# A change to a kernel

A Trainium2 kernel in raw Bass. Each change is traced through the code before it is run; then its result is given, and at the end why.

## The inputs

From the reference program:

~~~python
kernel_name = 'mk_pixart_resid_d4_seqx_r8_13fe7b'
~~~

The reference program's inputs, by name, type and shape:

~~~text
x: float32 [2, 512, 128]
ctx_1024: float32 [2, 77, 128]
condB_tau: float32 [2]
fside_BxS2_0: float32 [2, 77]
condB_pt: float32 [2]
_lenS2: int32 [2]
L0_xcond_Wq: float32 [128, 128]
L0_xcond_bq: float32 [128]
L0_xcond_Wk: float32 [128, 128]
L0_xcond_bk: float32 [128]
L0_xcond_Wv: float32 [128, 128]
L0_xcond_bv: float32 [128]
L0_xcond_Wo: float32 [128, 128]
L0_xcond_bo: float32 [128]
L0_ffn_Wr: float32 [128, 8]
L0_ffn_W1: float32 [8, 128, 512]
L0_ffn_b1: float32 [8, 512]
L0_ffn_W2: float32 [8, 512, 128]
L0_ffn_b2: float32 [8, 128]
L1_xcond_Wq: float32 [128, 128]
L1_xcond_bq: float32 [128]
L1_xcond_Wk: float32 [128, 128]
L1_xcond_bk: float32 [128]
L1_xcond_Wv: float32 [128, 128]
L1_xcond_bv: float32 [128]
L1_xcond_Wo: float32 [128, 128]
L1_xcond_bo: float32 [128]
L1_ffn_router_w: float32 [16, 128]
L1_ffn_gate_up_proj: float32 [16, 128, 256]
L1_ffn_down_proj: float32 [16, 128, 128]
L1_ffn_shared_gate_w: float32 [512, 128]
L1_ffn_shared_up_w: float32 [512, 128]
L1_ffn_shared_down_w: float32 [128, 512]
L2_xcond_W_a: float32 [128, 128]
L2_xcond_W_c: float32 [128, 256]
L2_ffn_sg: float32 [352, 128]
L2_ffn_su: float32 [352, 128]
L2_ffn_sd: float32 [128, 352]
L2_ffn_rg: float32 [7, 352, 128]
L2_ffn_ru: float32 [7, 352, 128]
L2_ffn_rd: float32 [7, 128, 352]
L2_ffn_wr: float32 [7, 128]
L2_ffn_rb: float32 [7]
L3_xcond_Wq: float32 [128, 128]
L3_xcond_bq: float32 [128]
L3_xcond_Wk: float32 [128, 128]
L3_xcond_bk: float32 [128]
L3_xcond_Wv: float32 [128, 128]
L3_xcond_bv: float32 [128]
L3_xcond_Wo: float32 [128, 128]
L3_xcond_bo: float32 [128]
L3_ffn_wqkv: float32 [2, 128, 1536]
L3_ffn_q_scale: float32 [2, 64]
L3_ffn_k_scale: float32 [2, 64]
L3_ffn_wo: float32 [2, 512, 128]
L3_ffn_ln_g: float32 [2, 128]
L3_ffn_ln_b: float32 [2, 128]
L3_ffn_w1: float32 [2, 128, 682]
L3_ffn_b1: float32 [2, 682]
L3_ffn_w2: float32 [2, 341, 128]
L3_ffn_b2: float32 [2, 128]
~~~

## The kernel

This version passes the check below. Parts that the changes do not touch are left out, as marked.

~~~python
from contextlib import ExitStack
import numpy as np
import concourse.bass as bass
from concourse import mybir
F32 = mybir.dt.float32
F32R = mybir.dt.float32r
BF16 = mybir.dt.bfloat16
U32 = mybir.dt.uint32
I32 = mybir.dt.int32
ACT = mybir.ActivationFunctionType
ALU = mybir.AluOpType
AX = mybir.AxisListType
P = 128
B = 2
S = 512
T = B * S
NT = T // P
HT = NT // B
L = 77
EPS = 1e-5
H = 16
DK = P // H
G = 4
HG = H // G
GW = HG * L
NC = -(-H * L // P)
VW = H * (DK + 1)
VG = B * NC // 4
RING = 3
WMAX = 1088
UB = 4
LH = 8
LD = 64
INNER = LH * LD
WIN = 64
QK_SCALE = 8.0
DEPTH = 2
CH3 = 3
L3W = 3 * INNER + 4 * P + 2 * CH3 * P + CH3 * P
C_ID = 0
C_KM = C_ID + P
C_DM = C_KM + HG
C_VM = C_DM + 2
C_IO = C_VM + B * NC * H
C_SH = C_IO + L + 1
C_SE = C_SH + P
C_MS = C_SE + P
NCONST = C_MS + P + WIN
V_BQ = 0
V_BK = V_BQ + 3 * G
V_BV = V_BK + 3 * G
V_B1 = V_BV + 3
V_B2 = V_B1 + 32
V_LG = V_B2 + 8
V_LB = V_LG + DEPTH
# ... lines 56 to 58 left out
V_TAU = V_B23 + DEPTH
V_DEL = V_TAU + B * L
V_PT = V_DEL + B * L
V_RB = V_PT + B
V_QS = V_RB + 8
NVEC = V_QS + DEPTH * 4 * LD
NROW = 3 * P
MOE = ("gelu", "top1", "top2")
def moe_plan():
    plans = []
    first = 0
    for kind, experts, chunks in (("gelu", 8, 4), ("top1", 4 + 16, 1), ("top2", 8, 3)):
        units = [(e, b, c) for e in range(experts) for b in range(B) for c in range(chunks)]
        plans.append(dict(kind=kind, experts=experts, chunks=chunks, first=first, units=units))
        first += experts
    return plans, first
class Count:
    def __init__(self, engine, semaphore):
        self.engine, self.semaphore, self.value = engine, semaphore, 0
    def done(self, instruction):
        self.value += 1
        instruction.then_inc(self.semaphore, 1)
    def wait(self):
        self.engine.wait_ge(self.semaphore, self.value)
def build(nc, d, out, stages):
    plans, n_ring = moe_plan()
    ctx = ExitStack()
    with ctx:
        def sb(name, shape, dt=F32, where=None):
            return (where or ctx).enter_context(nc.sbuf_tensor(name, shape, dt))
        def sem(name):
            return ctx.enter_context(nc.semaphore(name))
        ps = ctx.enter_context(nc.psum_tensor("ps", [P, 8, S], F32))
        bank = [ps[:, i, :] for i in range(8)]
        x = sb("x", [P, NT, P])
        xn = sb("xn", [P, NT, P])
        x_hi = sb("x_hi", [P, T], F32R)
        x_lo = sb("x_lo", [P, T], F32R)
        cst = sb("cst", [P, NCONST])
        vec = sb("vec", [P, NVEC])
# ... lines 99 to 103 left out
        mhalf = sb("mhalf", [P, 16])
# ... lines 105 to 119 left out
        wq_hi = sb("wq_hi", [P, G * 96], F32R, early)
        wq_lo = sb("wq_lo", [P, G * 96], F32R, early)
# ... lines 122 to 143 left out
        att = ExitStack()
        qs = sb("qs", [P, G, T], F32R, att)
# ... lines 146 to 231 left out
        ATT_HEAD = (0, 2, 6)
        MOE_HEAD = (1, 3, 5)
# ... lines 234 to 236 left out
        n_ring = sum(p["experts"] for m, p in enumerate(plans) if ("moe", m) in order)
        WIDTH = (1024, 384, 1088)
        before = {st: 2 * n for n, st in enumerate(order)}
# ... lines 240 to 248 left out
        V_BANK = (0, 1, 2, 3, 7)
        v_stage = [ytmp[:, 0, :], ytmp[:, 1, :], gate[:, 0, :], gate[:, 1, :], gate[:, 2, :]]
        LAG = {"gelu": 2, "top1": 3, "top2": 2, "geglu": 2}
        def half(t, b):
            return t[:, b * S:(b + 1) * S]
        def tiles(b):
            return range(HT * b, HT * (b + 1))
        def first_of_group(kind, e, c):
            return c == 0 and (kind != "top1" or e in (0, 4))
        def last_of_group(kind, chunks, e, c):
            return c == chunks - 1 and (kind != "top1" or e in (3, 19))
        def group_of(kind, e, b):
            if kind == "top1":
                return (0 if e < 4 else 2) + b
            return 2 * e + b
        def rows_of(kind, c):
            return 96 if kind == "top2" and c == 2 else P
        def hid_cols(kind, c, up):
            if kind == "gelu":
                return c * P
            if kind == "top1":
                return up * P
            return up * 352 + c * P
        def out_cols(kind, c):
            return {"gelu": 512, "top1": 256, "top2": 704}[kind] + c * P
        def w3_parts(layer, c0, width):
            if layer == 1 and c0 >= 3 * INNER:
                w = slice(c0 - 3 * INNER, c0 - 3 * INNER + width)
                return w3b_hi[:, w], w3b_lo[:, w]
            return w3_hi[:, c0:c0 + width], w3_lo[:, c0:c0 + width]
        block = ctx.enter_context(nc.Block())
        @block.sync
        def _(sp):
            sp.dma_start(cst[:, :], d["consts"]).then_inc(s["ld_cst"], 16)
            sp.dma_start(x[:, :, :], d["x"]).then_inc(s["ld_x"], 16)
            sp.dma_start(vec[:, :], d["vec"]).then_inc(s["ld_cst"], 16)
            sp.dma_start(ctxT[:, :], d["ctxT"]).then_inc(s["ld_ctx"], 16)
            sp.dma_start(aw[:, 0, :], d["aw"][:, 0, :]).then_inc(s["ld_aw"], 16)
            sp.dma_start(ctx_rep[:, :, :], d["ctx_rep"]).then_inc(s["ld_ctx"], 16)
            sp.dma_start(rows[:, :], d["rows"]).then_inc(s["ld_ctx"], 16)
            sp.dma_start(rw[:, :], d["rw"]).then_inc(s["ld_rw"], 16)
            sp.dma_start(aw[:, 1:3, :], d["aw"][:, 1:3, :]).then_inc(s["ld_aw_more"], 16)
            sp.dma_start(l2w[:, :], d["l2w"]).then_inc(s["ld_l2"], 16)
            sp.dma_start(ctx_n[:, :, :], d["ctx_n"]).then_inc(s["ld_l2"], 16)
            sp.dma_start(slen[:, :], d["slen"]).then_inc(s["ld_l2"], 16)
            for n in range(n_ring):
                if n >= RING:
                    sp.wait_ge(s["wlo_ready"], n - RING + 1)
                m = 0 if n < 8 else 1 if n < 28 else 2
                width = WIDTH[m]
                src = d["w" + str(m)][n - plans[m]["first"]]
                sp.dma_start(w_raw[:, n % RING, 0:width], src).then_inc(s_w[n % RING], 16)
            for layer in range(DEPTH):
                if ("loc", layer) not in order:
                    continue
                if layer == 0:
                    sp.wait_ge(s["wlo_ready"], n_ring)
                    sp.wait_ge(s["out_ps"], sum(n_units))
                else:
                    sp.wait_ge(s["w3lo_ready"], 2)
                sp.dma_start(w3_raw[:, 0:3 * INNER], d["w3"][layer, :, 0:3 * INNER]).then_inc(s["ld_w3"], 16)
                sp.dma_start(w3_raw[:, 3 * INNER:L3W], d["w3"][layer, :, 3 * INNER:L3W]).then_inc(s["ld_w3"], 16)
                if layer == 0:
                    sp.wait_ge(s["x_added"], before[("loc", 0)])
                    sp.dma_start(rope_raw[:, :, :, :], d["rope"]).then_inc(s["ld_rope"], 16)
            for b in range(B):
                sp.wait_ge(s["x_added"], 2 * len(order) - B + b + 1)
                sp.dma_start(out[:, 4 * b:4 * b + 4, :], x[:, 4 * b:4 * b + 4, :]).then_inc(s["stored"], 16)
            sp.wait_ge(s["stored"], 16 * B)
        @block.tensor
        def _(pe):
            def three(dst, a_h, a_l, b_h, b_l, start=True, stop=True):
                pe.matmul(dst, a_h, b_h, start=start, stop=False)
                pe.matmul(dst, a_l, b_h, start=False, stop=False)
                return pe.matmul(dst, a_h, b_l, start=False, stop=stop)
            def turn_x(ln, jx, b):
                pe.wait_ge(s["xn_ready"], 2 * ln + b + 1)
                for k, t in enumerate(tiles(b)):
                    last = pe.transpose(bank[6 + b][:, k * P:(k + 1) * P], xn[:, t, :], ident)
                last.then_inc(s["xT_ps"], 1)
            def head(ln, jx):
                for b in range(B):
                    turn_x(ln, jx, b)
            def attention(i):
                j = ATT_HEAD[i]
                if i == 0:
                    pe.wait_ge(s["ld_cst"], 32)
                    pe.wait_ge(s["ld_ctx"], 48)
                    pe.wait_ge(s["pool_set"], 2)
                else:
                    pe.wait_ge(s["x_added"], before[("att", i)])
                pe.wait_ge(s["ld_aw" if i == 0 else "ld_aw_more"], 16)
                for g in range(G):
                    pe.matmul(bank[4 + g // 3][0:96, (g % 3) * B * L:(g % 3 + 1) * B * L],
                              aw[:, i, 384 + 96 * g:480 + 96 * g], ctxT[:, :], start=True, stop=True)
                pe.matmul(bank[5][0:1, 2 * P:3 * P], vec[:, V_BV + i:V_BV + i + 1], aw[:, i, 896:1024],
                          start=True, stop=True).then_inc(s["k_ps"], 1)
                for vg in range(VG):
                    for q in range(4):
                        c = 4 * vg + q
                        last = pe.matmul(bank[V_BANK[vg]][:, q * P:(q + 1) * P],
                                         ctx_rep[:, c // NC, (c % NC) * P:(c % NC + 1) * P],
                                         aw[:, i, 768:896], start=True, stop=True)
                    last.then_inc(s["v_ps"], 1)
                pe.wait_ge(s["v_taken"], VG * (i + 1))
                head(j, j)
                pe.wait_ge(s["wsplit"], i + 1)
                for b in range(B):
                    pe.wait_ge(s["xlo_ready"], 2 * j + b + 1)
                    for g in range(G):
                        if b == 1:
                            pe.wait_ge(s["q_lo"], 8 * i + g + 1)
                        w = slice(96 * g, 96 * g + 96)
                        three(bank[g][0:96, :], wq_hi[:, w], wq_lo[:, w], half(x_hi, b), half(x_lo, b))\
                            .then_inc(s["q_ps"], 1)
                def scores(t):
                    pe.wait_ge(s["q_lo"], 8 * i + (8 if t >= HT or t == 0 else 4))
                    if t == 0:
                        pe.wait_ge(s["k_ready"], i + 1)
                        pe.wait_ge(s["pool_set"], 3 + i)
                    else:
                        pe.wait_ge(s["sub_done"], NT * i + t)
                    for g in range(G):
                        last = pe.matmul(bank[g][:, 0:GW], qs[:, g, t * P:(t + 1) * P], k_st[:, t // HT, g, :],
                                         start=True, stop=True)
                    last.then_inc(s["score_ps"], 1)
                def turn(t):
                    pe.wait_ge(s["exp_done"], NT * i + t + 1)
                    for k in range(3):
                        n = 3 * (NT * i + t) + k
                        if 3 * t + k >= 2:
                            pe.wait_ge(s["pt_ready"], n - 1)
                        for c in range(4 * k, min(4 * k + 4, NC)):
                            last = pe.transpose(bank[4 + n % 2][:, (c % 4) * P:(c % 4 + 1) * P],
                                                e_sb[:, t % 2, c * P:(c + 1) * P], ident)
                        last.then_inc(s["pt_ps"], 1)
                def values(t):
                    pe.wait_ge(s["pt_ready"], 3 * (NT * i + t) + 3)
                    if t == 0:
                        pe.wait_ge(s["v_ready"], VG * (i + 1))
                    if t > 0:
                        pe.wait_ge(s["on_ready"], NT * i + t)
                    for c in range(NC):
                        last = pe.matmul(bank[7][:, 0:VW], pT[:, t % 2, c * P:(c + 1) * P],
                                         v_bd[:, (t // HT) * NC + c, :, :].rearrange("p h d -> p (h d)"),
                                         start=(c == 0), stop=(c == NC - 1))
                    last.then_inc(s["pv_ps"], 1)
                def turn_out(b):
                    pe.wait_ge(s["on_ready"], NT * i + HT * b + HT)
                    if b == 1:
                        pe.wait_ge(s["x_added"], before[("att", i)] + 1)
                    for k, t in enumerate(tiles(b)):
                        last = pe.transpose(bank[6][:, k * P:(k + 1) * P], on[:, t, :], ident)
                    last.then_inc(s["oT_ps"], 1)
                def project(b):
                    pe.wait_ge(s["oT_lo_ready"], 2 * i + b + 1)
                    pe.wait_ge(s["brow_ready"], i + 1)
                    for k in range(HT):
                        c = slice(k * P, (k + 1) * P)
                        pe.matmul(bank[6][:, c], ones[:, :], brow[:, :], start=True, stop=False)
                        last = three(bank[6][:, c], oT_hi[:, c], oT_lo[:, c], wo_hi[:, :], wo_lo[:, :], start=False)
                    last.then_inc(s["ao_ps"], 1)
                scores(0)
                for t in range(NT):
                    if t + 1 < NT:
                        scores(t + 1)
                    turn(t)
                    values(t)
                    if t == 4:
                        turn_out(0)
                    if t == 5:
                        project(0)
                turn_out(1)
                project(1)
            def feed_forward(kind, m, jx, units, chunks, hid_w, out_w):
                lag, ub, gb = LAG[kind], unit_base[m], group_base[m]
                for n in range(len(units) + lag):
                    if n < len(units):
                        e, b, c = units[n]
# ... lines 428 to 439 left out
                        for up in range(1 if kind == "gelu" else 2):
                            h, lo = hid_w(e, c, up)
                            last = three(bank[2 + 2 * (n % 3) + up][0:r, :], h, lo, half(x_hi, b), half(x_lo, b))
                        last.then_inc(s["hid_ps"], 1)
                    if n == 2 and kind != "geglu":
# ... lines 445 to 478 left out
                def hid_w(e, c, up):
                    slot, c0 = (p["first"] + e) % RING, hid_cols(kind, c, up)
                    w = slice(c0, c0 + rows_of(kind, c))
                    return w_hi[:, slot, w], w_lo[:, slot, w]
                def out_w(e, c, r):
                    slot, c0 = (p["first"] + e) % RING, out_cols(kind, c)
                    return w_hi[0:r, slot, c0:c0 + P], w_lo[0:r, slot, c0:c0 + P]
# ... lines 486 to 526 left out
            def local(layer):
# ... lines 528 to 537 left out
                def proj(t, what):
                    c = slice(t * P, (t + 1) * P)
                    if what == 0:
                        pe.wait_ge(s["xlo_ready"], 2 * ja + (2 if t >= HT or t == 0 else 1))
                        pe.wait_ge(s["w3lo_ready"], 2 * layer + 1)
                        if t > 0:
# ... lines 544 to 553 left out
                def turn_qk(t, what):
                    if what == 0:
                        pe.wait_ge(s["qk_ready"], n0 + t + 1)
                    if 2 * t + what > 0:
                        pe.wait_ge(s["qkT_ready"], 2 * (n0 + t) + what)
                    if what == 0 and t > 2:
                        pe.wait_ge(s["olo_ready"], n0 + t - 2)
                    for c in range(4):
                        last = pe.transpose(bank[5][:, c * P:(c + 1) * P], qk[:, t % 2, what, c * P:(c + 1) * P], ident)
                    last.then_inc(s["qkT_ps"], 1)
# ... lines 564 to 577 left out
                def turn_p(q):
                    t, pair = divmod(q, 4)
                    g = 4 * n0 + q
                    pe.wait_ge(s["p3_ready"], g + 1)
                    if q >= 2:
                        pe.wait_ge(s["pT3_odd" if q % 2 else "pT3_even"], g // 2)
                    for hh in range(2):
                        for blk in range(0 if t % HT else 1, 2):
                            k = 2 * hh + blk
                            last = pe.transpose(bank[2 + q % 2][:, k * P:(k + 1) * P],
                                                p3[:, q % 2, hh, blk * P:(blk + 1) * P], ident)
                    last.then_inc(s["pT3_ps"], 1)
# ... lines 590 to 604 left out
                def turn_o(t):
                    pe.wait_ge(s["on3_ready"], n0 + t + 1)
                    pe.wait_ge(s["qkT_ready"], 2 * (n0 + min(t + 2, NT - 1)) + 2)
                    if t > 0:
                        pe.wait_ge(s["olo_ready"], n0 + t)
                    for c in range(4):
                        last = pe.transpose(bank[5][:, c * P:(c + 1) * P], on3[:, t % 2, c * P:(c + 1) * P], ident)
                    last.then_inc(s["o3_ps"], 1)
                def out3(t):
                    pe.wait_ge(s["olo_ready"], n0 + t + 1)
                    pe.wait_ge(s["w3lo_ready"], 2 * layer + 2)
                    pe.wait_ge(s["kr_ready"], n0 + min(t + 4, NT))
                    if t > 0:
                        pe.wait_ge(s["x3_added"], n0 + t)
                    for c in range(4):
                        cc = slice(c * P, (c + 1) * P)
                        last = three(bank[7][:, 0:P], o_hi[:, t % 2, cc], o_lo[:, t % 2, cc],
                                     *w3_parts(layer, 3 * INNER + c * P, P), start=(c == 0), stop=(c == 3))
                    last.then_inc(s["o3_out"], 1)
                def shift(b):
                    pe.wait_ge(s["x3_added"], n0 + HT * (b + 1))
                    if b == 0:
                        pe.wait_ge(s["v3_ready"], n0 + NT)
                    pe.matmul(bank[6 + b][:, 0:HT * 64], cst[:, C_SH:C_SH + P], x[:, HT * b:HT * b + HT, 64:P],
                              start=True, stop=False)
                    pe.matmul(bank[6 + b][:, 64:HT * 64], cst[:, C_SE:C_SE + P], x[:, HT * b:HT * b + HT - 1, 64:P],
                              start=False, stop=True).then_inc(s["shift_ps"], 1)
                pe.wait_ge(s["pool_set"], 6)
                for what in range(3):
                    proj(0, what)
# ... lines 635 to 669 left out
                def hid_w(e, c, up):
                    return w3_parts(layer, 4 * INNER + ((1 - up) * CH3 + c) * P, P)
                def out_w(e, c, r):
                    return w3_parts(layer, 4 * INNER + (2 * CH3 + c) * P, P)
# ... lines 674 to 679 left out
            for what, i in order:
                {"att": attention, "moe": routed, "l2x": lambda i: l2_attention(), "loc": local}[what](i)
        @block.scalar
        def _(act):
            step = Count(act, s["act_step"])
            def split_w(n):
                m = 0 if n < 8 else 1 if n < 28 else 2
                act.wait_ge(s_w[n % RING], 16 * (n // RING + 1))
                if n >= RING:
                    act.wait_ge(s["out_ps"], units_through[n - RING])
                act.activation(w_hi[:, n % RING, 0:WIDTH[m]], w_raw[:, n % RING, 0:WIDTH[m]], ACT.Copy)\
                    .then_inc(s["whi_ready"], 1)
            def head(jx):
                for b in range(B):
                    act.wait_ge(s["xT_ps"], 2 * jx + b + 1)
                    act.activation(half(x_hi, b), bank[6 + b], ACT.Copy).then_inc(s["xhi_ready"], 1)
            def split_w3(layer, part):
                w = (slice(0, 3 * INNER), slice(3 * INNER, L3W))[part]
                act.wait_ge(s["ld_w3"], 32 * (layer + 1))
                act.activation(w3_parts(layer, w.start, w.stop - w.start)[0], w3_raw[:, w], ACT.Copy)\
                    .then_inc(s["w3hi_ready"], 1)
            def attention(i):
                for vg in range(VG):
                    act.wait_ge(s["v_ps"], VG * i + vg + 1)
                    act.activation(v_stage[vg], bank[V_BANK[vg]], ACT.Copy).then_inc(s["v_taken"], 1)
                head(ATT_HEAD[i])
                for n in range(2 * G):
                    b, g = divmod(n, G)
                    act.wait_ge(s["q_ps"], 8 * i + n + 1)
                    if n == 0:
                        act.wait_ge(s["pool_set"], 3 + i)
                    act.activation(half(qs[0:96, g, :], b), bank[g][0:96, :], ACT.Identity,
                                   bias=vec[0:96, V_BQ + G * i + g:V_BQ + G * i + g + 1]).then_inc(s["q_hi"], 1)
                def out_hi(b):
                    act.wait_ge(s["oT_ps"], 2 * i + b + 1)
                    if b == 1:
                        act.wait_ge(s["ao_ps"], 2 * i + 1)
                    act.activation(oT_hi[:, :], bank[6], ACT.Copy).then_inc(s["oT_hi_ready"], 1)
                for t in range(NT):
                    act.wait_ge(s["sub_done"], NT * i + t + 1)
                    act.activation(e_sb[:, t % 2, 0:H * L], e_sb[:, t % 2, 0:H * L], ACT.Exp).then_inc(s["exp_done"], 1)
                    if t == 5:
                        out_hi(0)
                    if i == 2 and t in (2, 3) and ("loc", 0) in order:
                        split_w3(0, t - 2)
                    if t >= 2:
                        act.wait_ge(s["pv_ps"], NT * i + t - 1)
                    for k in range(3):
                        n = 3 * (NT * i + t) + k
                        w = min(4, NC - 4 * k) * P
                        act.wait_ge(s["pt_ps"], n + 1)
                        act.activation(pT[:, t % 2, 4 * k * P:4 * k * P + w], bank[4 + n % 2][:, 0:w], ACT.Copy)\
                            .then_inc(s["pt_ready"], 1)
                out_hi(1)
            def take_h(layer, b):
                jf = 8 + 2 * layer
                act.wait_ge(s["xT_ps"], 2 * jf + b + 1)
                act.activation(ytmp[:, b, :], bank[6 + b], ACT.Identity, bias=vec[:, V_LB + layer:V_LB + layer + 1],
                               scale=vec[:, V_LG + layer:V_LG + layer + 1]).then_inc(s["hF_ready"], 1)
                act.wait_ge(s["hF_ready"], 2 * layer + b + 1)
                act.activation(half(x_hi, b), ytmp[:, b, :], ACT.Copy).then_inc(s["xhi_ready"], 1)
            def feed_forward(kind, m, units):
                ub, pb = unit_base[m], prod_base[m]
                for n in range(len(units) + 1):
                    if kind == "geglu" and n == 2:
                        take_h(m - 3, 1)
                    if n < len(units):
                        e, b, c = units[n]
                        r = rows_of(kind, c)
                        g = ub + n
                        if kind != "geglu" and b == 0 and c == 0 and plans[m]["first"] + e + 1 < n_ring:
                            split_w(plans[m]["first"] + e + 1)
                        routed_top1 = kind == "top1" and e >= 4
                        if routed_top1:
# ... lines 754 to 778 left out
                    if n == 2 and kind != "geglu":
                        ne = 16 if kind == "top1" else 8
                        for hb in range(B):
                            act.wait_ge(s["cT_ps"], 2 * m + hb + 1)
                            act.activation(half(cT[0:ne, :], hb), bank[hb][0:ne, :], ACT.Copy).then_inc(s["cT_ready"], 1)
                        act.wait_ge(s["cT_ready"], 2 * m + 2)
                        for r in range(4):
                            act.dma_start(crow[32 * r:32 * r + 1, 0:ne // 4, :], cT[r:ne:4, :]).then_inc(s["ld_row"], 16)
            def routed(m):
                head(MOE_HEAD[m])
                act.wait_ge(s["rt_sub"], m + 1)
                if m == 1:
                    act.activation(sm[:, 0, :], m8[:, :, 0], ACT.Exp, scale=-1.0).then_inc(s["rt_exp"], 1)
                else:
                    ne = 8 if m == 0 else 7
                    act.activation(lg[:, :, 0:ne], lg[:, :, 0:ne], ACT.Exp).then_inc(s["rt_exp"], 1)
                feed_forward(plans[m]["kind"], m, plans[m]["units"])
# ... lines 796 to 809 left out
            def local(layer):
# ... lines 811 to 820 left out
                def square(t, what):
                    act.wait_ge(s[("q3_ps", "k3_ps")[what]], n0 + t + 1)
                    if t > 0 and what == 0:
                        act.wait_ge(s["ssq_ready"], n0 + t)
                    act.activation(sq[:, what, :], bank[6 + what], ACT.Square).then_inc(s["sq_ready"], 1)
                def take_v(t):
                    act.wait_ge(s["v3_ps"], n0 + t + 1)
                    act.activation(v_all[:, t, :], bank[6], ACT.Copy).then_inc(s["v3_ready"], 1)
                def take_qk(t, what):
                    act.wait_ge(s["qkT_ps"], 2 * (n0 + t) + what + 1)
                    src = bank[5].rearrange("p (c n) -> p c n", c=4)
                    if what:
                        act.activation(kT[:, :, t * P:(t + 1) * P], src, ACT.Copy).then_inc(s["qkT_ready"], 1)
                        return
                    if t == 0:
                        act.wait_ge(s["pool_set"], 6)
                    act.activation(qT[0:LD, t % 2, 0:LH:2, :], src[0:LD], ACT.Copy)
                    act.activation(qT[LD:P, t % 2, 1:LH:2, :], src[LD:P], ACT.Copy).then_inc(s["qkT_ready"], 1)
# ... lines 839 to 851 left out
                def take_p(q):
                    t = q // 4
                    act.wait_ge(s["pT3_ps"], 4 * n0 + q + 1)
                    if q >= 2:
                        act.wait_ge(s["pv3_ps"], 4 * n0 + q - 1)
                    blk = slice(0 if t % HT else 1, 2)
                    src = bank[3].rearrange("p (h k n) -> p h k n", h=2, k=2)[:, :, blk, :]
                    act.activation(pT3[:, 1, :, :].rearrange("p (h k) n -> p h k n", h=2)[:, :, blk, :], src, ACT.Copy)\
                        .then_inc(s["pT3_odd"], 1)
                def out_hi(t):
                    act.wait_ge(s["o3_ps"], n0 + t + 1)
                    if t >= 2:
                        act.wait_ge(s["o3_out"], n0 + t - 1)
                    act.activation(o_hi[:, t % 2, :], bank[5], ACT.Copy).then_inc(s["ohi_ready"], 1)
# ... lines 866 to 896 left out
                feed_forward("geglu", m, [(0, b, c) for b in range(B) for c in range(CH3)])
            if n_ring:
                split_w(0)
            for what, i in order:
                {"att": attention, "moe": routed, "l2x": lambda i: l2_attention(), "loc": local}[what](i)
                if (what, i) == ("att", 0):
                    act.wait_ge(s["gauss_d2"], 1)
                    act.activation(gauss[:, :, :], gauss[:, :, :], ACT.Exp, scale=-1.0 / 128.0)\
                        .then_inc(s["gauss_ready"], 1)
        @block.gpsimd
        def _(pool):
            step = Count(pool, s["pool_step"])
            def split_w(n):
                m = 0 if n < 8 else 1 if n < 28 else 2
                pool.wait_ge(s["whi_ready"], n + 1)
                w = slice(0, WIDTH[m])
                pool.tensor_tensor(w_lo[:, n % RING, w], w_raw[:, n % RING, w], w_hi[:, n % RING, w].bitcast(F32),
                                   ALU.subtract).then_inc(s["wlo_ready"], 1)
            def norm(ln, halves=range(B)):
                for b in halves:
                    pool.wait_ge(s["ve_ready"], 2 * ln + b + 1)
                    pool.tensor_tensor(rstd[:, HT * b:HT * b + HT], ve[:, HT * b:HT * b + HT], mhalf[:, 0:HT], ALU.pow)\
                        .then_inc(s["rstd_ready"], 1)
            def split_w3(layer, part):
                w = (slice(0, 3 * INNER), slice(3 * INNER, L3W))[part]
                pool.wait_ge(s["w3hi_ready"], 2 * layer + part + 1)
                hi, lo = w3_parts(layer, w.start, w.stop - w.start)
                pool.tensor_tensor(lo, w3_raw[:, w], hi.bitcast(F32), ALU.subtract)\
                    .then_inc(s["w3lo_ready"], 1)
            def attention(i):
                if i > 0:
                    pool.wait_ge(s["x_added"], before[("att", i)])
                step.done(pool.memset(e_sb[:, :, H * L:NC * P], 0.0))
                step.wait()
                pool.memset(qs[96:P, :, :].bitcast(F32), 1.0).then_inc(s["pool_set"], 1)
                pool.wait_ge(s["pool_set"], 3 + i)
                norm(ATT_HEAD[i])
                if i == 0:
                    pool.wait_ge(s["ld_cst"], 32)
                for vg in range(VG):
                    pool.wait_ge(s["v_taken"], VG * i + vg + 1)
                    src = v_stage[vg].rearrange("p (c h d) -> p c h d", c=4, h=H)
                    m = cst[:, C_VM + 4 * vg * H:C_VM + 4 * (vg + 1) * H].rearrange("p (c h) -> p c h", c=4)
                    for q in range(4):
                        last = pool.tensor_tensor(v_bd[:, 4 * vg + q, :, 0:DK], src[:, q, :, :],
                                                  m[:, q, :].unsqueeze(2).to_broadcast([P, H, DK]), ALU.mult)
                    last.then_inc(s["v_ready"], 1)
                if i == 2 and ("loc", 0) in order:
                    split_w3(0, 0)
                    split_w3(0, 1)
            def routed(m):
                p = plans[m]
                kind, gb, cb = p["kind"], group_base[m], cb_base[m]
                norm(MOE_HEAD[m])
                skip = {"gelu": 0, "top1": 4, "top2": 1}[kind]
                def weights_of(e):
# ... lines 953 to 955 left out
                    if w >= 2:
                        if kind == "top1":
                            pool.wait_ge(s["scaled"], 2 * (w - 1))
                        else:
                            pool.wait_ge(s["y_taken"], gb + 2 * (e - 1))
                    pool.wait_ge(s["wlo_ready"], min(p["first"] + max(e - 1, 0) + 2, n_ring))
                    if kind != "top1" and e >= 3:
                        pool.wait_ge(s["acc_added"], 14 * (m // 2) + 2 * (e - 2))
# ... lines 964 to 966 left out
                def add(e, b):
                    pool.wait_ge(s["y_taken"], gb + 2 * e + b + 1)
                    pool.tensor_tensor(half(acc, b), half(acc, b), ytmp[:, b, :], ALU.add).then_inc(s["acc_added"], 1)
                for e in range(p["experts"]):
                    if p["first"] + e + 1 < n_ring:
                        split_w(p["first"] + e + 1)
                    if e == 0 and skip == 0:
                        weights_of(0)
# ... lines 975 to 982 left out
            def local(layer):
                n0 = NT * layer
                if layer == 0:
                    pool.wait_ge(s["x_added"], before[("loc", 0)])
                    norm(7)
                    step.done(pool.memset(p3[:, :, :, 0:WIN], 0.0))
                    step.wait()
                    pool.memset(qT[:, :, :, :], 0.0).then_inc(s["pool_set"], 1)
                for t in range(NT):
                    n = n0 + t
# ... lines 993 to 998 left out
                    step.wait()
                    k = qk[:, t % 2, 1, :].rearrange("p (h d) -> p h d", h=LH)
                    pool.tensor_tensor(k, k, rn[:, t % 2, LH:2 * LH].unsqueeze(2).to_broadcast([P, LH, LD]), ALU.mult)\
                        .then_inc(s["qk_ready"], 1)
                norm(8 + layer, (0,))
                if layer == 0 and ("loc", 1) in order:
                    split_w3(1, 0)
                    split_w3(1, 1)
                norm(8 + layer, (1,))
                if layer == 1:
                    pool.wait_ge(s["xn_ready"], 2 * 9 + 2)
                    pool.wait_ge(s["kept"], 1)
                    pool.tensor_tensor(x[:, :, :], x[:, :, :], kept[:, :, :], ALU.add).then_inc(s["kept_added"], 1)
            pool.memset(mhalf[:, :], -0.5).then_inc(s["pool_set"], 1)
            pool.memset(ones[:, :], 1.0).then_inc(s["pool_set"], 1)
            if n_ring:
                split_w(0)
            for what, i in order:
                {"att": attention, "moe": routed, "l2x": lambda i: norm(L2_HEAD), "loc": local}[what](i)
        @block.vector
        def _(dve):
            step = Count(dve, s["dve_step"])
            def then(instruction):
                step.done(instruction)
                step.wait()
            def split_low(dst, full, upper):
                return dve.tensor_tensor(dst, full, upper.bitcast(F32), ALU.subtract)
            def statistics(b):
                for t in tiles(b):
                    last = dve.bn_stats(stats[:, t, 0:6], x[:, t, :])
                then(last)
            def variance(b, width):
                for t in tiles(b):
                    last = dve.bn_aggr(mv[:, t, :], stats[:, t, 0:width])
                then(last)
                dve.tensor_scalar(ve[:, HT * b:HT * b + HT], mv[:, HT * b:HT * b + HT, 1], EPS, None, ALU.add)\
                    .then_inc(s["ve_ready"], 1)
            def normal(ln, b):
                dve.wait_ge(s["rstd_ready"], 2 * ln + b + 1)
                for t in tiles(b):
                    last = dve.tensor_scalar(xn[:, t, :], x[:, t, :], mv[:, t, 0:1], rstd[:, t:t + 1],
                                             ALU.subtract, ALU.mult)
                last.then_inc(s["xn_ready"], 1)
            def low(jx, b):
                dve.wait_ge(s["xhi_ready"], 2 * jx + b + 1)
                split_low(half(x_lo, b), bank[6 + b], half(x_hi, b)).then_inc(s["xlo_ready"], 1)
            def head(ln, jx):
                for b in range(B):
                    statistics(b)
                    variance(b, 6)
                for b in range(B):
                    normal(ln, b)
                for b in range(B):
                    low(jx, b)
            def shifted_statistics(layer, b):
                dve.wait_ge(s["shift_ps"], 2 * layer + b + 1)
                for k, t in enumerate(tiles(b)):
                    dve.bn_stats(stats[:, t, 0:6], x[:, t, 0:64])
                    last = dve.bn_stats(stats[:, t, 6:12], bank[6 + b][:, 64 * k:64 * k + 64])
                then(last)
                variance(b, 12)
            def shifted_norm(layer, b):
                dve.wait_ge(s["rstd_ready"], 2 * (8 + layer) + b + 1)
                for k, t in enumerate(tiles(b)):
                    dve.tensor_scalar(xn[:, t, 0:64], x[:, t, 0:64], mv[:, t, 0:1], rstd[:, t:t + 1],
                                      ALU.subtract, ALU.mult)
                    last = dve.tensor_scalar(xn[:, t, 64:P], bank[6 + b][:, 64 * k:64 * k + 64], mv[:, t, 0:1],
                                             rstd[:, t:t + 1], ALU.subtract, ALU.mult)
                last.then_inc(s["xn_ready"], 1)
            def shifted_low(layer, b):
                dve.wait_ge(s["xhi_ready"], 2 * (8 + 2 * layer) + b + 1)
                split_low(half(x_lo, b), ytmp[:, b, :], half(x_hi, b)).then_inc(s["xlo_ready"], 1)
            def x_tiles(b):
                return x[:, HT * b:HT * b + HT, :].rearrange("p t d -> p (t d)")
            def attention(i):
                w = aw[:, i, :]
                jh = ATT_HEAD[i]
                def keys_full():
                    dve.wait_ge(s["ld_aw" if i == 0 else "ld_aw_more"], 16)
                    dve.tensor_copy(wq_hi[:, :], w[:, 0:384])
                    then(dve.tensor_copy(wo_hi[:, :], w[:, 896:1024]))
                    split_low(wq_lo[:, :], w[:, 0:384], wq_hi[:, :])
                    split_low(wo_lo[:, :], w[:, 896:1024], wo_hi[:, :]).then_inc(s["wsplit"], 1)
                    dve.wait_ge(s["k_ps"], i + 1)
                    for g in range(G):
# ... lines 1084 to 1088 left out
                def keys_stacked():
                    then(dve.tensor_copy(k_x[:, :, :], k_f[:, :, :]))
                    then(split_low(k_x[32:64, :, :], k_f[32:64, :, :], k_x[32:64, :, :]))
                    for g in range(G):
                        src = k_x[:, g, :].bitcast(F32).rearrange("p (b k) -> p b k", b=B)
                        last = dve.tensor_tensor(
                            k_st[0:96, :, g, :].rearrange("p b (j k) -> p b j k", j=HG),
                            src.unsqueeze(2).to_broadcast([96, B, HG, L]),
                            cst[0:96, C_KM:C_KM + HG].unsqueeze(1).unsqueeze(3).to_broadcast([96, B, HG, L]), ALU.mult)
                    last.then_inc(s["k_ready"], 1)
                    dve.tensor_tensor(brow[:, :], bank[5][0:1, 2 * P:3 * P], rows[0:1, i * P:(i + 1) * P], ALU.add)\
                        .then_inc(s["brow_ready"], 1)
                for b in range(B):
                    statistics(b)
                    variance(b, 6)
                keys_full()
                for b in range(B):
                    normal(jh, b)
                low(jh, 0)
                keys_stacked()
                low(jh, 1)
                for n in range(2 * G):
                    b, g = divmod(n, G)
                    dve.wait_ge(s["q_hi"], 8 * i + n + 1)
                    q = half(qs[64:96, g, :], b)
                    dve.scalar_tensor_tensor(out=q, in0=bank[g][64:96, :], scalar=vec[64:96, V_BQ + G * i + g:V_BQ + G * i + g + 1],
                                             in1=q.bitcast(F32), op0=ALU.add, op1=ALU.subtract).then_inc(s["q_lo"], 1)
                def maximum(t):
                    n = NT * i + t
                    sp_ = ps[:, 0:4, 0:GW].rearrange("p g (j k) -> p g j k", j=HG)
                    m = mx[:, t % 2, :].rearrange("p (g j) -> p g j", g=G)
                    dve.wait_ge(s["score_ps"], n + 1)
                    then(dve.tensor_reduce(m, sp_, AX.X, ALU.max))
                    if t >= 2:
                        dve.wait_ge(s["pt_ps"], 3 * (n - 1))
                    dve.tensor_tensor(e_sb[:, t % 2, 0:H * L].rearrange("p (g j k) -> p g j k", g=G, j=HG), sp_,
                                      m.unsqueeze(3).to_broadcast([P, G, HG, L]), ALU.subtract).then_inc(s["sub_done"], 1)
                def normalise(t):
                    dve.wait_ge(s["pv_ps"], NT * i + t + 1)
                    o = bank[7][:, 0:VW].rearrange("p (h d) -> p h d", h=H)
                    then(dve.reciprocal(rsum[:, t % 2, :], o[:, :, DK]))
                    dve.tensor_tensor(on[:, t, :].rearrange("p (h d) -> p h d", h=H), o[:, :, 0:DK],
                                      rsum[:, t % 2, :].unsqueeze(2).to_broadcast([P, H, DK]), ALU.mult)\
                        .then_inc(s["on_ready"], 1)
                def out_lo(b):
                    dve.wait_ge(s["oT_hi_ready"], 2 * i + b + 1)
                    split_low(oT_lo[:, :], bank[6], oT_hi[:, :]).then_inc(s["oT_lo_ready"], 1)
                def add(b):
                    dve.wait_ge(s["ao_ps"], 2 * i + b + 1)
                    dve.tensor_tensor(x_tiles(b), x_tiles(b), bank[6], ALU.add).then_inc(s["x_added"], 1)
                for t in range(NT):
                    maximum(t)
                    if t >= 1:
                        normalise(t - 1)
                    if t == 5:
                        out_lo(0)
                    if t == 6:
                        add(0)
                normalise(NT - 1)
                out_lo(1)
                add(1)
                dve.wait_ge(s["x_added"], before[("att", i)] + 2)
            def feed_forward(kind, m, units, chunks):
                ub, pb, gb = unit_base[m], prod_base[m], group_base[m]
                lag = LAG[kind]
                def lower(u, full):
                    r = rows_of(kind, units[u][2])
                    k = (ub + u) % UB
                    split_low(a_lo[0:r, k, :], full[0:r, (ub + u) % 3, :], a_hi[0:r, k, :]).then_inc(s["alo_ready"], 1)
                def take_y(e, b):
# ... lines 1159 to 1162 left out
                    if kind == "geglu":
                        v = V_B23 + m - 3
                        i_ = dve.tensor_scalar(half(acc, b), bank[b], vec[:, v:v + 1], None, ALU.add)
                    elif kind == "top1":
                        i_ = dve.tensor_copy(half(acc, b) if e < 4 else ytmp[:, b, :], bank[b])
                    elif w < 0:
                        i_ = dve.tensor_copy(half(acc, b), bank[b])
                    else:
                        dve.wait_ge(s["cb_ready"], cb_base[m] + w + 1)
                        if e >= 2:
                            dve.wait_ge(s["acc_added"], 14 * (m // 2) + 2 * (e - 2) + b + 1)
                        dst = half(acc, b) if e == 0 else ytmp[:, b, :]
                        if kind == "gelu":
                            i_ = dve.scalar_tensor_tensor(out=dst, in0=bank[b], scalar=vec[:, V_B2 + e:V_B2 + e + 1],
                                                          in1=half(cB[:, w % 2, :], b), op0=ALU.add, op1=ALU.mult)
                        else:
                            i_ = dve.tensor_tensor(dst, bank[b], half(cB[:, w % 2, :], b), ALU.mult)
                    i_.then_inc(s["y_taken"], 1)
                for n in range(len(units) + lag + 1):
# ... lines 1182 to 1292 left out
            def l2_attention():
# ... lines 1294 to 1305 left out
                for b in range(B):
# ... lines 1307 to 1312 left out
                    then(dve.tensor_reduce(l2m[:, 0, ts], z, AX.X, ALU.max))
                    dve.tensor_tensor(z, z, every(l2m[:, 0, ts]), ALU.subtract).then_inc(s["s_sub"], 1)
                dve.wait_ge(s["gauss_ready"], 1)
                for b in range(B):
# ... lines 1317 to 1347 left out
                def scale_tables(layer):
                    for k in range(4):
                        v = V_QS + (4 * layer + k) * LD
                        last = dve.tensor_tensor(rope[:, k, :, :], rope_raw[:, k, :, :],
                                                 vec[:, v:v + LD].unsqueeze(1).to_broadcast([P, HT, LD]), ALU.mult)
                    then(last)
# ... lines 1354 to 1364 left out
                def rotate(t, what):
                    dve.wait_ge(s["sq_ready"], 2 * (n0 + t) + what + 1)
                    if what == 0 and t > 0:
                        dve.wait_ge(s["qk_ready"], n0 + t)
                    src = bank[6 + what].rearrange("p (h d) -> p h d", h=LH)
                    swapped = bank[6 + what].rearrange("p (h a d) -> p h a d", h=LH, a=2)[:, :, ::-1, :]
                    c, sn = rope[:, 2 * what, t % HT, :], rope[:, 2 * what + 1, t % HT, :]
                    dve.tensor_tensor(r1[:, what, :].rearrange("p (h d) -> p h d", h=LH), src,
                                      c.unsqueeze(1).to_broadcast([P, LH, LD]), ALU.mult)
                    dve.tensor_tensor(r2[:, what, :].rearrange("p (h a d) -> p h a d", h=LH, a=2), swapped,
                                      sn.rearrange("p (a d) -> p a d", a=2).unsqueeze(1).to_broadcast([P, LH, 2, LD // 2]),
                                      ALU.mult).then_inc(s[("rot_ready", "kr_ready")[what]], 1)
                def norms(t):
                    n = n0 + t
                    dve.wait_ge(s["sq_ready"], 2 * n + 2)
                    if t >= 1:
                        dve.wait_ge(s["qk_ready"], n)
                    then(dve.tensor_reduce(ssq[:, t % 2, :], sq[:, :, :].rearrange("p w (h d) -> p (w h) d", h=LH),
                                           AX.X, ALU.add))
                    dve.tensor_scalar(ssq[:, t % 2, :], ssq[:, t % 2, :], 1e-24, None, ALU.max).then_inc(s["ssq_ready"], 1)
                def query_scale(t):
                    dve.wait_ge(s["qk_ready"], n0 + t + 1)
                    if t >= 2:
                        dve.wait_ge(s["p3_ready"], 4 * (n0 + t) - 4)
                    dve.tensor_scalar(rq[:, t % 2, 0, :], rn[:, t % 2, 0:LH], QK_SCALE, None, ALU.mult)
                    then(dve.tensor_scalar(rq[:, t % 2, 1, :], rn[:, t % 2, 0:LH], -QK_SCALE, None, ALU.mult))
                def maximum(q):
                    t, pair = divmod(q, 4)
                    w = P + (WIN if t % HT else 0)
                    dve.wait_ge(s["sim_ps"], 4 * n0 + q + 1)
                    h = slice(2 * pair, 2 * pair + 2)
                    then(dve.tensor_reduce(mx3[:, t % 2, h],
                                           bank[q % 2][:, 0:384].rearrange("p (h k) -> p h k", h=2)[:, :, 0:w], AX.X, ALU.max))
                    dve.tensor_tensor(nb3[:, t % 2, h], mx3[:, t % 2, h], rq[:, t % 2, 1, h], ALU.mult)\
                        .then_inc(s["nb_ready"], 1)
                def normalise(t):
                    dve.wait_ge(s["pv3_ps"], 4 * (n0 + t) + 4)
                    if t >= 2:
                        dve.wait_ge(s["o3_ps"], n0 + t - 1)
                    then(dve.reciprocal(rs3[:, t % 2, :], sum3[:, t % 2, :]))
                    dve.tensor_tensor(on3[:, t % 2, :].rearrange("p (h d) -> p h d", h=LH),
                                      bank[4].rearrange("p (h d) -> p h d", h=LH),
                                      rs3[:, t % 2, :].unsqueeze(2).to_broadcast([P, LH, LD]), ALU.mult)\
                        .then_inc(s["on3_ready"], 1)
                def out_lo(t):
                    dve.wait_ge(s["ohi_ready"], n0 + t + 1)
                    split_low(o_lo[:, t % 2, :], bank[5], o_hi[:, t % 2, :]).then_inc(s["olo_ready"], 1)
                def add(t):
                    dve.wait_ge(s["o3_out"], n0 + t + 1)
                    dve.tensor_tensor(x[:, t, :], x[:, t, :], bank[7][:, 0:P], ALU.add).then_inc(s["x3_added"], 1)
# ... lines 1415 to 1535 left out
def lay_out(a):
# ... lines 1537 to 1543 left out
    rep[:, :, :H * L] = np.tile(cT, (1, 1, H))
    d["ctx_rep"] = rep
    d["ctx_n"] = c.transpose(1, 0, 2)
    att = ("L0", "L1", "L3")
    aw = np.zeros((P, 3, 1024), f)
    vec = np.zeros((P, NVEC), f)
    rows = np.zeros((1, NROW), f)
    def stack(w):
        return np.repeat(w.reshape(-1, G, 1, 32), 3, axis=2).reshape(-1, G * 96)
# ... lines 1553 to 1623 left out
STAGES = 9
def kernel(**inputs):
    import concourse.bacc as bacc
    from concourse.bass_utils import run_bass_kernel_spmd
    nc = bacc.Bacc("TRN2", target_bir_lowering=False, num_devices=1)
    arrays = {f"in_{k}": v for k, v in lay_out({k: np.asarray(v) for k, v in inputs.items()}).items()}
    d = {k[3:]: nc.dram_tensor(k, v.shape, mybir.dt.from_np(v.dtype), kind="ExternalInput").ap() for k, v in arrays.items()}
    out = nc.dram_tensor("out", (P, NT, P), F32, kind="ExternalOutput").ap()
    build(nc, d, out, STAGES)
    r = run_bass_kernel_spmd(nc, [arrays], core_ids=[0])
    return np.asarray(r.results[0]["out"]).transpose(1, 0, 2).reshape(B, S, P)
~~~

## The check

Each version is built for the chip and then run in the instruction-level simulator with its race detector on. The run must end, and the outputs must be finite and agree with the reference within bounds. A version can fail by a data race, a semaphore race, a deadlock, NaN or inf, wrong values, a read of memory that it has not written, or a refusal by the build. The simulator fills memory that was never written with NaN and refuses most reads of bytes that still belong to an earlier tile.

## Change 1, to the kernel above

~~~diff
--- before.py
+++ after.py
@@ -352,21 +352,22 @@
                     last.then_inc(s["v_ps"], 1)
                 pe.wait_ge(s["v_taken"], VG * (i + 1))
                 head(j, j)
-                pe.wait_ge(s["wsplit"], i + 1)
-                for b in range(B):
+                def queries(b):
+                    pe.wait_ge(s["wsplit"], i + 1)
                     pe.wait_ge(s["xlo_ready"], 2 * j + b + 1)
+                    if b == 1:
+                        pe.wait_ge(s["k_ready"], i + 1)
                     for g in range(G):
-                        if b == 1:
-                            pe.wait_ge(s["q_lo"], 8 * i + g + 1)
                         w = slice(96 * g, 96 * g + 96)
-                        three(bank[g][0:96, :], wq_hi[:, w], wq_lo[:, w], half(x_hi, b), half(x_lo, b))\
+                        three(bank[4 * b + g][0:96, :], wq_hi[:, w], wq_lo[:, w], half(x_hi, b), half(x_lo, b))\
                             .then_inc(s["q_ps"], 1)
                 def scores(t):
-                    pe.wait_ge(s["q_lo"], 8 * i + (8 if t >= HT or t == 0 else 4))
                     if t == 0:
+                        pe.wait_ge(s["q_lo"], 8 * i + 4)
                         pe.wait_ge(s["k_ready"], i + 1)
                         pe.wait_ge(s["pool_set"], 3 + i)
                     else:
+                        pe.wait_ge(s["q_lo"], 8 * i + 8)
                         pe.wait_ge(s["sub_done"], NT * i + t)
                     for g in range(G):
                         last = pe.matmul(bank[g][:, 0:GW], qs[:, g, t * P:(t + 1) * P], k_st[:, t // HT, g, :],
@@ -408,7 +409,9 @@
                         pe.matmul(bank[6][:, c], ones[:, :], brow[:, :], start=True, stop=False)
                         last = three(bank[6][:, c], oT_hi[:, c], oT_lo[:, c], wo_hi[:, :], wo_lo[:, :], start=False)
                     last.then_inc(s["ao_ps"], 1)
+                queries(0)
                 scores(0)
+                queries(1)
                 for t in range(NT):
                     if t + 1 < NT:
                         scores(t + 1)
@@ -708,7 +711,7 @@
                     act.wait_ge(s["q_ps"], 8 * i + n + 1)
                     if n == 0:
                         act.wait_ge(s["pool_set"], 3 + i)
-                    act.activation(half(qs[0:96, g, :], b), bank[g][0:96, :], ACT.Identity,
+                    act.activation(half(qs[0:96, g, :], b), bank[n][0:96, :], ACT.Identity,
                                    bias=vec[0:96, V_BQ + G * i + g:V_BQ + G * i + g + 1]).then_inc(s["q_hi"], 1)
                 def out_hi(b):
                     act.wait_ge(s["oT_ps"], 2 * i + b + 1)
@@ -924,13 +927,13 @@
                 pool.tensor_tensor(lo, w3_raw[:, w], hi.bitcast(F32), ALU.subtract)\
                     .then_inc(s["w3lo_ready"], 1)
             def attention(i):
+                norm(ATT_HEAD[i])
                 if i > 0:
                     pool.wait_ge(s["x_added"], before[("att", i)])
                 step.done(pool.memset(e_sb[:, :, H * L:NC * P], 0.0))
                 step.wait()
                 pool.memset(qs[96:P, :, :].bitcast(F32), 1.0).then_inc(s["pool_set"], 1)
                 pool.wait_ge(s["pool_set"], 3 + i)
-                norm(ATT_HEAD[i])
                 if i == 0:
                     pool.wait_ge(s["ld_cst"], 32)
                 for vg in range(VG):
@@ -1011,10 +1014,10 @@
                     pool.tensor_tensor(x[:, :, :], x[:, :, :], kept[:, :, :], ALU.add).then_inc(s["kept_added"], 1)
             pool.memset(mhalf[:, :], -0.5).then_inc(s["pool_set"], 1)
             pool.memset(ones[:, :], 1.0).then_inc(s["pool_set"], 1)
-            if n_ring:
-                split_w(0)
             for what, i in order:
                 {"att": attention, "moe": routed, "l2x": lambda i: norm(L2_HEAD), "loc": local}[what](i)
+                if (what, i) == ("att", 0) and n_ring:
+                    split_w(0)
         @block.vector
         def _(dve):
             step = Count(dve, s["dve_step"])
@@ -1107,12 +1110,14 @@
                 low(jh, 0)
                 keys_stacked()
                 low(jh, 1)
-                for n in range(2 * G):
-                    b, g = divmod(n, G)
-                    dve.wait_ge(s["q_hi"], 8 * i + n + 1)
-                    q = half(qs[64:96, g, :], b)
-                    dve.scalar_tensor_tensor(out=q, in0=bank[g][64:96, :], scalar=vec[64:96, V_BQ + G * i + g:V_BQ + G * i + g + 1],
-                                             in1=q.bitcast(F32), op0=ALU.add, op1=ALU.subtract).then_inc(s["q_lo"], 1)
+                def query_low(b):
+                    for g in range(G):
+                        n = G * b + g
+                        dve.wait_ge(s["q_hi"], 8 * i + n + 1)
+                        q = half(qs[64:96, g, :], b)
+                        dve.scalar_tensor_tensor(out=q, in0=bank[n][64:96, :],
+                                                 scalar=vec[64:96, V_BQ + G * i + g:V_BQ + G * i + g + 1],
+                                                 in1=q.bitcast(F32), op0=ALU.add, op1=ALU.subtract).then_inc(s["q_lo"], 1)
                 def maximum(t):
                     n = NT * i + t
                     sp_ = ps[:, 0:4, 0:GW].rearrange("p g (j k) -> p g j k", j=HG)
@@ -1136,8 +1141,11 @@
                 def add(b):
                     dve.wait_ge(s["ao_ps"], 2 * i + b + 1)
                     dve.tensor_tensor(x_tiles(b), x_tiles(b), bank[6], ALU.add).then_inc(s["x_added"], 1)
+                query_low(0)
                 for t in range(NT):
                     maximum(t)
+                    if t == 0:
+                        query_low(1)
                     if t >= 1:
                         normalise(t - 1)
                     if t == 5:
~~~

### Trace

1. The hunks in order.
   - PE: the query loop becomes `queries(b)`. Half 1 moves to `bank[4 * b + g]` (banks 4 to 7), its `q_lo` waits go, and a `k_ready` wait is added.
   - PE: `scores(0)` now waits for `q_lo` 8i+4, and later scores wait for 8i+8.
   - PE: the issue order becomes `queries(0)`, `scores(0)`, `queries(1)`.
   - ACT: the query copy reads `bank[n]`.
   - Pool: `norm(ATT_HEAD[i])` moves to the top of `attention`, above the memsets and `pool.wait_ge(s["pool_set"], 3 + i)`.
   - Pool: `split_w(0)` moves after attention 0.
   - DVE: `query_low(b)` reads `bank[n]`. Half 0 runs before the t loop, half 1 after `maximum(0)`.

2. Banks 0 to 3 for half 0. `pe.wait_ge(s["v_taken"], VG * (i + 1))` precedes `queries(0)`, so the value stages have left banks 0 to 3 and 7. With i=0, `q_ps` reaches 4, ACT raises `q_hi` to 4, and DVE raises `q_lo` to 4. `scores(0)` waits for `q_lo` 4 before it overwrites columns 0:308 of banks 0 to 3. Each DVE increment follows its own `q_hi` wait, so the ACT reads are covered too. This is ordered.

3. Do banks 6 and 7 still hold transposed x when `queries(1)` writes them? They are read by ACT in `head` and by DVE in `low(jh, b)`. `queries(1)` waits for `xlo_ready` 2j+2, raised by `low(jh, 1)`, which itself waited for `xhi_ready`. Both readers of both banks are finished.

4. Do banks 4 and 5 still hold keys? The copies into `k_f` are partly left out, but `k_ready` comes from DVE work after them. One read follows that increment: `dve.tensor_tensor(brow[:, :], bank[5][0:1, 2 * P:3 * P], ...)`. With `k_ready` alone, g=1 of `queries(1)` could write bank 5 during it. The preceding `xlo_ready` wait needs `low(jh, 1)`, issued after `brow` on DVE. The Trainium skill states that DVE is strict FIFO and that a following op does not start until the pipe empties. The `brow` read therefore ends before that increment.

5. Reuse of banks 4 to 7 by later stages. `scores(1)` waits for `q_lo` 8, which needs ACT and DVE to have read banks 4 to 7. `turn(0)` (banks 4 and 5) and `values(0)` (bank 7) come after it on PE. `turn_out(0)` in bank 6 is later still. The middle trip t=4 and the last trip t=7 use already released banks. For i=2 the targets are 20 and 24, the same pattern.

6. Can the new order deadlock? PE: `queries(0)`, `scores(0)`, `queries(1)`, `scores(1)`. DVE: `query_low(0)`, `maximum(0)`, `query_low(1)`. ACT: copies n=0..7, then exp 0. `maximum(0)` needs only `score_ps` 1. Copies 4 to 7 need `queries(1)`, which needs neither exp nor `sub_done`. `scores(1)` needs `q_lo` 8 and `sub_done` 1, both reachable. No cycle is seen.

7. Query operands. Half 0 of `qs` spans columns 0:512 and half 1 spans 512:1024, so ACT writing half 1 while PE reads columns 0:128 does not overlap. The new bank slices keep partitions 0:96 and 64:96 and a full 512-column bank, as legal as the earlier slices. The DVE low result still follows its `q_hi` wait. Partitions 96:128 of `qs` are covered by the `pool_set` 3+i wait in `scores(0)`.

8. Moved `split_w(0)`. Pool attention 0 needs `ve_ready`, `pool_step`, `pool_set`, `ld_cst` and `v_taken`, none of which depends on `wlo_ready`. SP stops at ring load n=3 until `wlo_ready` 1, but the attention loads are issued earlier. After attention 0 the split runs and the ring proceeds. The order of splits, 0 then 1, is unchanged.

9. Moved `norm`, i=1 and 2. It needs `ve_ready` 2·ln+1 and 2·ln+2, which DVE raises before any wait on this attention's Pool work. Earlier readers of `rstd` are DVE operations issued before those increments. The `x_added` wait still precedes the memsets of `e_sb` and `qs`. No trouble for these trips.

10. Moved `norm`, i=0. Who writes `mhalf` before the first read, and what orders it? The writer is `pool.memset(mhalf[:, :], -0.5).then_inc(s["pool_set"], 1)`, followed by the `ones` memset. Before the change, Pool raised `pool_set` to 3 with the `qs` memset and waited for 3 before `norm`, so `mhalf` had certainly landed. That same wait now stands below `norm`. In the new stream Pool issues memset `mhalf`, memset `ones`, waits for `ve_ready` 1, then issues `pool.tensor_tensor(rstd..., ve..., mhalf[:, 0:HT], ALU.pow)`. `split_w(0)`, with its `whi_ready` wait, has left the gap as well.

11. Does `ve_ready` close the gap indirectly? DVE raises it after `bn_stats`, `bn_aggr` and an add on `ve`; these printed operations read `x` and statistics and take nothing from Pool. The only printed consumer of `pool_set` 2 is PE, and its products do not precede `ve_ready`. DVE's prelude is left out; no printed line there supplies an edge.

12. Does Pool program order close it? The Trainium skill, on GPSIMD, says consecutive Pool instructions are not a barrier between Q7 cores, and that completion gates only what waits on the semaphore. The stale-read case it measured is across cores, whereas here each core reads its own partitions, so silicon may well be benign. The kernel nevertheless waits between dependent Pool operations, as `step.wait()` before the `qk` multiply shows. A detector that orders only by semaphores sees an unordered write and read of `mhalf`. The `ones` memset between them adds no edge.

13. Weighing. The bank moves and the split query loops are ordered by `xlo_ready`, `q_lo` and `k_ready`, the later `split_w(0)` by `whi_ready` and `wlo_ready`. The one access left without an ordering line is the first `norm` reading `mhalf` ahead of `pool_set` 3. It is met at the start of attention 0. Values would most likely be right in time, so the forecast is a reported data race on `mhalf`. The doubt is whether same-core Pool order or an unseen DVE wait counts as an edge.

Verdict before the run: it fails with a data race (chance of passing: 36 in 100).

### Result

The version failed with a data race.

~~~text
RaceCondition: Single-core race (core 0)
READ(mhalf) without proper synchronization with prior op WRITE(mhalf) which is Pool instruction #5, but this READ is only synchronized with Pool instructions through #4.
Prior Instruction I-7079 :  PL Memset out=[dt.float32@mhalf_set:[[16, 128], [1, 16]]] mode=Const constant=3204448256  update:S[pool_set]++1
Current Instruction I-7082 :  PL TensorTensor wait:S[ve_ready]>=1 out=[dt.float32@rstd_set:[[8, 128], [1, 4]]] in=[dt.float32@ve_set:[[8, 128], [1, 4]], dt.float32@mhalf_set:[[16, 128], [1, 4]]] op=AluOpType.pow  update:S[rstd_ready]++1
~~~

## Trying a fix

Step 10 found it: Pool instruction #5, I-7079, writes `mhalf` with -0.5, and I-7082, the first `norm` of attention 0, reads it after only `ve_ready` 1. A repair must make Pool wait on `pool_set` after the two memsets, ahead of every `norm`, whatever stage comes first.

~~~diff
--- before.py
+++ after.py
@@ -1015,4 +1015,5 @@
             pool.memset(mhalf[:, :], -0.5).then_inc(s["pool_set"], 1)
             pool.memset(ones[:, :], 1.0).then_inc(s["pool_set"], 1)
+            pool.wait_ge(s["pool_set"], 2)
             for what, i in order:
                 {"att": attention, "moe": routed, "l2x": lambda i: norm(L2_HEAD), "loc": local}[what](i)
~~~

The two memsets are the only increments ahead of the wait, so a count of 2 means both have landed. The third increment follows the wait in Pool's own stream, and neither memset waits for anything, so no deadlock or semaphore race is added. The moved `norm` keeps its place. The remaining risk is a second fault hidden by this early stop, in the bank moves, the `brow` read of bank 5 or the later `split_w(0)`; steps 2 to 8 argue for these. Chance of passing: 85 in 100.

The patched version passed the check.

The run confirms that `pool.wait_ge(s["pool_set"], 2)` cures the race with every hunk kept; the patched version was not run on a chip. The cause's "must make Pool wait on `pool_set` after the two memsets, ahead of every `norm`" is too strong: a wait for 1 right behind the `mhalf` memset would order the same read. No other printed place needs mending.

## Why change 1 failed

The deciding rule comes from the message: the checker does not accept Pool queue order as ordering a write before a later read. Until the change, the `pool_set` wait for 3 above `norm` supplied that order.

On a chip it is unclear. Both operands cover partitions from 0, so each Q7 core reads what it wrote itself. The stale reads that the Trainium skill measured were across cores. The chip case is not run.

The trace in hindsight. Steps 10 to 12 decided it, with the exact pair and the lost wait.

Step 4 is false in "a following op does not start until the pipe empties": the Trainium skill adds that an op that is not held starts earlier, and by its model `low(jh, 1)`, starting in quadrant 0 like `brow`, is not held on the printed operands. The ordering drawn from it was still accepted, since the patched version keeps those lines.

Step 12's semaphore-only detector was a guess; the message bears it out for this pair on Pool. Step 11 left DVE's unseen prelude open; the message shows that no edge came from there. The bank moves, the query order and the later `split_w(0)` stand unchanged in the patched version, which passed in the simulator.

To carry over. When an operation is moved above a semaphore wait, check whether that wait was what ordered the earlier writes of its operands, those of its own engine included, such as a constant's memset. Queue order on Pool did not satisfy the checker here.
